# A change to a kernel

A Trainium2 kernel in raw Bass. Each change is traced through the code before it is run; then its result is given, and at the end why.

## The kernel

This version passes the check below. Parts that the changes do not touch are left out, as marked.

~~~python
from contextlib import ExitStack
import concourse.bass as bass
from concourse import mybir
F32 = mybir.dt.float32
F32R = mybir.dt.float32r
I32 = mybir.dt.int32
ALU = mybir.AluOpType
ACT = mybir.ActivationFunctionType
AX_X, AX_XY = mybir.AxisListType.X, mybir.AxisListType.XY
P = 128
MASKED = 1.0e30
EPS = 1.0e-5
# ... lines 13 to 17 left out
TAKES = {
    "pre_load": ("adj", "x", "pre_pen"), "post_load": ("adj", "post_pen", "adjf"),
    "att_xt": ("light", "xt"), "att_scores": ("light",),
    "att_pt": ("light",), "att_pv": ("light",),
# ... lines 22 to 28 stand in the diff
}
def takes(step):
# ... lines 31 to 34 left out
    if name == "att_scores" and (a[0] == "pre" or a[2] == 0):
        out.append(a[0] + "_t")
    if name in ("att_pt", "att_pv", "att_exp"):
# ... lines 38 to 44 stand in the diff
    if name == "att_norm" and a[0] == "pre" and (a[1] % 2 == 1 or a[1] == 0):
        out.append("x1")
    return out
HALF = """
# ... lines 49 to 56 stand in the diff
gru_z(0,0,0)
gru_in(0,0,0)  att_pt(pre,1,0,1)  pre_load(1,1)  gru_new(-1,1,1)
gru_hn(0,0,1)  gru_split(-1,1)  att_wh(post,-2,0,0)  att_wh(post,-2,0,1)  rel_h1(-2,1)  att_pv(pre,1,0)  gru_turn(-1,1,0)
# ... lines 60 to 78 left out
gru_hn(0,1,0)  att_scores(post,-2,1,0)
gru_rzh(0,1,0)  att_norm(pre,1,1)  gru_fin(-1,0)  gru_nodes0(1)  att_xt(pre,2,0)  att_norm(post,-2,0)  att_prob(post,-2,1)
        gru_fin(-1,1)
# ... lines 82 to 88 stand in the diff
"""
FIRST = """
prep_first()  load_first()  pre_load(0)  load_ih()  att_xt(pre,0)  pre_load(1)  att_wh(pre,0,0)  att_wh(pre,0,1)
        att_scores(pre,0,0)  load_hh()  att_scores(pre,0,1)  att_xt(pre,1)  prep_ih(0)  att_prob(pre,0)  prep_ih(1)
        prep_ih(2)  prep_bias()  att_pt(pre,0,0)  prep_wl(0)  att_pt(pre,0,1)  prep_wl(1)  prep_wl(2)  att_wh(pre,1,0)
        scan(0)  prep_mul(0,0)  scan(1)  load_wl()  scan(2)  att_wh(pre,1,1)  prep_w3()  att_scores(pre,1,0)  att_pv(pre,0)
# ... lines 95 to 103 stand in the diff
gru_z(0,0,0)
gru_in(0,0,0)  scan(7)  scan(8)  gru_n(0,0,0)
gru_hn(0,0,1)  post_load(0)  att_res(pre,1)  gru_new(0,0,0)  att_prob(pre,2)  scan(9)  scan(10)
# ... lines 107 to 109 left out
gru_in(0,0,1)  att_pt(pre,2,0)  att_pt(pre,2,1)  scan(11)  pre_load(3)  att_xt(pre,3)  scan(12)  gru_n(0,0,1)  gru_new(0,0,1)
        gru_split(0,0)  scan(13)  att_pv(pre,2)  gru_turn(0,0,1)  att_exp(pre,2)  gru_load(1)  att_wh(pre,3,0)  att_res(pre,2)
        att_wh(pre,3,1)
gru_agg(0,1,0)
gru_agg(0,1,1)
# ... lines 115 to 129 stand in the diff
gru_z(1,0,0)
gru_in(1,0,0)  scan(24)  att_pt(pre,3,0)  att_pt(pre,3,1)  scan(25)  scan(26)  gru_n(1,0,0)  gru_turn(0,1,1)
gru_hn(1,0,1)
# ... lines 133 to 150 left out
gru_hn(1,1,0)  gru_new(0,2,0)  gru_n(0,2,1)  gru_new(0,2,1)
gru_rzh(1,1,0)  att_xt(pre,5)  att_pv(pre,4)  gru_fin(0,1)
gru_r(1,1,0)  att_exp(pre,4)  att_wh(pre,5,0)  att_norm(pre,3)  scan(29)  att_res(pre,4)  att_norm(pre,4)  att_wh(pre,5,1)
# ... lines 154 to 160 stand in the diff
gru_agg(2,0,0)
gru_agg(2,0,1)  att_scores(pre,5,1)  rel_split(0)  rel_adjt(0)
"""
LAST = """
rel_mask(-4)  gru_new(-2,1,0)
gru_hn(-1,0,0)
gru_rzh(-1,0,0)
gru_r(-1,0,0)  gru_n(-2,1,1)  gru_new(-2,1,1)
# ... lines 169 to 228 left out
def placed(step, t, halves):
    name, a = step[0], step[1:]
# ... lines 231 to 237 stand in the diff
def program_order(halves):
    def from_end(step):
        name, a = step[0], step[1:]
        at = 1 if name.startswith("att") else 0
        return (name,) + a[:at] + (a[at] + (halves if name.startswith("gru") else 2 * halves - 2),) + a[at + 1:]
    first, last = steps_of(FIRST), [from_end(s) for s in steps_of(LAST)]
# ... lines 244 to 256 left out
def bass_gnn_stack(nc, x, adj, L0_gnn_W, L0_gnn_a_src, L0_gnn_a_dst, L1_gnn_weight, L1_gnn_w_ih,
                   L1_gnn_w_hh, L1_gnn_b_ih, L1_gnn_b_hh, L2_gnn_adj, L2_gnn_weight, L2_gnn_bias,
                   L3_gnn_W, L3_gnn_a, out):
    B, N, D = x.shape
    R = L2_gnn_weight.shape[0]
    H0, F0 = L0_gnn_a_src.shape
    C = D // P
    G3 = 3 * D
    NL = L1_gnn_weight.shape[0]
# ... lines 266 to 273 left out
    with ExitStack() as ctx:
        def sb(name, shape, dt=F32):
            return ctx.enter_context(nc.sbuf_tensor(name, shape, dt))
        def sem(name):
            return ctx.enter_context(nc.semaphore(name))
        psum = ctx.enter_context(nc.psum_tensor("psum", [P, 8, 512], F32))
        ident = sb("ident", [P, P])
        whh_h, whh_l = sb("whh_h", [P, C, G3], F32R), sb("whh_l", [P, C, G3], F32R)
        wc_h, wc_l = sb("wc_h", [P, NL, C, G3], F32R), sb("wc_l", [P, NL, C, G3], F32R)
        w0_h, w0_l = sb("w0_h", [P, C, D + 2 * H0], F32R), sb("w0_l", [P, C, D + 2 * H0], F32R)
# ... lines 284 to 292 left out
        aug0, aug3 = sb("aug0", [P, C, 2 * H0]), sb("aug3", [P, C, 2])
# ... lines 294 to 296 left out
        with ExitStack() as early:
# ... lines 298 to 302 left out
            w0_raw, w3_raw = tmp("w0_raw", [P, C, D]), tmp("w3_raw", [P, C, D])
            a_src, a_dst, prod = tmp("a_src", [P, D]), tmp("a_dst", [P, D]), tmp("prod", [P, C, D])
# ... lines 305 to 311 left out
        ht = [None, sb("ht1", [P, C, 4 * P])]
        adj_t, hr_t = sb("adj_t", [P, 2 * P]), sb("hr_t", [P, C, 2 * P])
        y_t = [None, None] + [sb(f"y_t{i}", [P, 2, D]) for i in (2, 3)]
        x1 = [None] + [sb(f"x1{i}", [P, 4, D]) for i in (1, 2)]
# ... lines 316 to 319 left out
        x1[0], ht[0], y_t[0] = sb("x10", [P, 4, D]), sb("ht0", [P, C, 4 * P]), sb("y_t0", [P, 2, D])
# ... lines 321 to 328 left out
        x2_h, x2_l = sb("x2_h", [P, 2, D], F32R), sb("x2_l", [P, 2, D], F32R)
        adj_f = sb("adj_f", [P, 2, P])
# ... lines 331 to 337 stand in the diff
        ag_h, ag_l = sb("ag_h", [P, C, 4 * P], F32R), sb("ag_l", [P, C, 4 * P], F32R)
        Y_OF = {"pre": 0, "post": 1}
# ... lines 340 to 375 left out
        s_adjg, s_edges, s_adjf = sem("adjg_loaded"), sem("edges_ready"), sem("adjf_ready")
        s_stats, s_mom, s_eps, s_rstd, s_minus, s_shift = ([sem(f"{n}{i}") for i in range(4)]
                                                  for n in ("stats_ready", "moments_ready", "eps_added", "rstd_ready", "minus_ready", "shift_ready"))
        s_x1, s_x2 = sem("x1_ready"), sem("x2_ready")
        s_adjt_ps, s_adjt, s_mt1, s_mtr = sem("adjt_psum"), sem("adjt_ready"), sem("mask1_ready"), sem("maskr_ready")
        s_x2h, s_x2l, s_x2b = sem("x2_high"), sem("x2_low"), sem("x2_biased")
        s_h1_ps, s_h1h, s_h1l = sem("h1_psum"), sem("h1_high"), sem("h1_low")
# ... lines 383 to 389 stand in the diff
        s_ag_ps, s_ag_h, s_ag_l = sem("agg_psum"), sem("agg_high"), sem("agg_low")
        s_ph, s_pr, s_pz, s_pi = sem("hn_psum"), sem("r_psum"), sem("z_psum"), sem("in_psum")
# ... lines 392 to 397 left out
        s_id0, s_id = sem("ident_zeroed"), sem("ident_ready")
# ... lines 399 to 405 stand in the diff
        s_scan, s_top, s_top_ps, s_topT, s_others = sem("parts_scanned"), sem("tops_joined"), sem("top_turned"), sem("top_joined"), sem("others_ready")
        block = ctx.enter_context(nc.Block())
        LIGHT, PREP = psum[:, 0:4, :], psum[:, 4:8, :]
# ... lines 409 to 421 left out
        def units(k):
            return [u for u in (2 * k - 1, 2 * k) if 0 <= u < UNITS]
        def half_of(u):
            return (u + 1) // 2
        def place_of(u):
            return (u + 1) % 2
        def graphs(k):
            return slice(2 * place_of(units(k)[0]), 2 * place_of(units(k)[-1]) + 2)
        def nodes_of(k):
            return slice(graphs(k).start * P, graphs(k).stop * P)
        def each(k):
# ... lines 433 to 438 stand in the diff
            n = uses[(resource,) + step]
            return n % SLOTS[resource], n // SLOTS[resource]
        def slot(resource, *step):
            return ring(resource, *step)[0]
# ... lines 443 to 450 left out
        def last_read(resource, name, *a):
# ... lines 452 to 470 left out
            if name.startswith("rel"):
                return {
                    ("light", "rel_adjt"): s_adjt, ("adjt", "rel_adjt"): s_mt1, ("x2s", "rel_split"): s_h1_ps,
                    ("mt", "rel_mask"): s_h1_ps, ("light", "rel_h1"): s_h1l, ("h1", "rel_h1"): s_y_ps,
                    ("light", "rel_y1"): s_rel_y, ("yr", "rel_y1"): s_x3, ("light", "rel_rest"): s_rested,
                    ("x3", "rel_norm"): LAY["post"].min_ready,
# ... lines 477 to 490 stand in the diff
                return s_scan, a[0] + 1
# ... lines 492 to 495 left out
        def take(eng, resource, *step):
            n = uses[(resource,) + step]
            if n >= SLOTS[resource]:
                eng.wait_ge(*last_read(resource, *takers[resource][n - SLOTS[resource]]))
            return n % SLOTS[resource]
# ... lines 501 to 508 left out
        def _(sp):
# ... lines 510 to 516 left out
            def gru_load(k):
# ... lines 518 to 531 left out
            def scan(n):
                i = take(sp, "scan", "scan", n)
                size = B // SCANS
                sp.dma_start(parts[i][:], adj[n * size:(n + 1) * size].rearrange("g n m -> n g m")).then_inc(s_part[i], 16)
# ... lines 536 to 539 left out
        def _(pe):
            mm, turn = nc.tensor.matmul, nc.tensor.transpose
# ... lines 542 to 572 left out
            def prep_mul(l, j):
                i = take(pe, "prep", "prep_mul", l, j)
                prepped(pe, "prep_wl", l)
                prepped(pe, "prep_ih", j)
                for n, c in enumerate((j,) if j < C else range(C)):
                    cols = slice(0, 2 * D) if j < C else slice(2 * D, G3)
                    dst = PREP[:, i, :] if j < C else PREP[:, i, n * D:(n + 1) * D]
                    for e in range(C):
                        last = mm(dst, wlT[:, l, e, c * P:(c + 1) * P], ihT[:, e, cols], start=(e == 0), stop=(e == C - 1))
                last.then_inc(s_prep_ps, 1)
# ... lines 583 to 588 left out
            def att_xt(kind, u):
                L, i = LAY[kind], take(pe, "light", "att_xt", kind, u)
                if kind == "pre":
                    if u == 0:
                        pe.wait_ge(s_id, 1)
# ... lines 594 to 599 left out
                for c in range(C):
                    for q in range(2):
                        last = turn(LIGHT[:, i, (2 * c + q) * P:(2 * c + q + 1) * P], src[:, q, c * P:(c + 1) * P], ident[:])
                last.then_inc(L.xt_psum, 1)
            def att_wh(kind, u, q):
# ... lines 605 to 611 stand in the diff
                                              for c in range(C)]).then_inc(L.wh_psum, 1)
            def att_scores(kind, u, q):
                L, i = LAY[kind], take(pe, "light", "att_scores", kind, u, q)
                w = slot("wh", "att_wh", kind, u, 0)
                pe.wait_ge(L.wh_ready, 2 * u + (q if kind == "pre" else 1) + 1)
                cells = [(q, h) for h in range(L.heads)] if kind == "pre" else [(0, 0), (1, 0)]
                for k, (g, h) in enumerate(cells):
                    col = D + L.heads + h
                    last = turn(LIGHT[:, i, k * P:(k + 1) * P], wh[w][:, g, col:col + 1].to_broadcast([P, P]), ident[:])
                last.then_inc(L.sc_psum, 1)
# ... lines 622 to 628 left out
            def att_pv(kind, u):
# ... lines 630 to 632 left out
                for q in range(2):
                    for h in range(L.heads):
                        pi = slot(kind + "_pt", "att_pt", kind, u, q if kind == "pre" else 0)
                        at = (q * L.heads + h) * L.f
# ... lines 637 to 639 left out
            def rel_adjt(u):
                i = take(pe, "light", "rel_adjt", u)
                pe.wait_ge(s_adjf, u + 1)
                for q in range(2):
                    last = turn(LIGHT[:, i, q * P:(q + 1) * P], adj_f[:, q, :], ident[:])
                last.then_inc(s_adjt_ps, 1)
            def neighbours(dst, mask):
                for c in range(C):
                    for q in range(2):
                        at = (2 * c + q) * P
# ... lines 650 to 657 left out
            def rel_y1(u):
# ... lines 659 to 662 left out
                for q in range(2):
                    rows = slice(q * P, (q + 1) * P)
# ... lines 665 to 667 left out
            def rel_rest(u):
# ... lines 669 to 671 left out
                with pe.If(any_other > 0):
                    for r in range(2, R + 1):
# ... lines 674 to 677 left out
                        neighbours(LIGHT[:, i, :], mt1).then_inc(s_hr_ps, 1)
                        pe.wait_ge(s_hr, n)
                        for q in range(2):
                            for c in range(C):
# ... lines 682 to 704 stand in the diff
            def rows_of(gate, c):
                return slice(gate * D + c * P, gate * D + (c + 1) * P)
# ... lines 707 to 710 left out
                return last
            def gru_hn(k, l, c):
# ... lines 713 to 719 stand in the diff
                accumulate(HN_PS[:, nodes_of(k)], gate_terms(rows_of(2, c), whh_h, whh_l, ht_h[k % 2], ht_l[k % 2], nodes_of(k)), True, True).then_inc(s_ph, 1)
            def gru_rzh(k, l, c):
                after(pe, s_r, half_of_turn(k, l, c) - 1)
                accumulate(R_PS[:, nodes_of(k)], gate_terms(rows_of(0, c), whh_h, whh_l, ht_h[k % 2], ht_l[k % 2], nodes_of(k)), True, False)
                after(pe, s_z, half_of_turn(k, l, c) - 1)
# ... lines 725 to 731 stand in the diff
            def gru_in(k, l, c):
                after(pe, s_t2, half_of_turn(k, l, c) - 1)
                accumulate(IN_PS[:, nodes_of(k)], gate_terms(rows_of(2, c), wc_h[:, l], wc_l[:, l], ag_h, ag_l, nodes_of(k)), True, True).then_inc(s_pi, 1)
# ... lines 735 to 740 left out
            def gru_turn(k, l, hf):
                pe.wait_ge(s_hnew, half_of_turn(k, l, 1))
                turn_back(take(pe, "light", "gru_turn", k, l, hf), k, hf, s_nd_ps)
            def gru_fin(k, hf):
                pe.wait_ge(s_hnew, half_of_turn(k, NL - 1, 1))
                turn_back(take(pe, "light", "gru_fin", k, hf), k, hf, s_fin_ps)
# ... lines 747 to 753 stand in the diff
            f = nc.scalar.activation
            any_other = None
            with nc.allow_non_contiguous_dma(reason="a few bias columns and broadcast rows, once"):
                act.dma_start(a_src[:], L0_gnn_a_src.rearrange("(a h) f -> a (h f)", a=1).broadcast_to([P, D])).then_inc(s_arows, 16)
                act.dma_start(a_dst[:], L0_gnn_a_dst.rearrange("(a h) f -> a (h f)", a=1).broadcast_to([P, D])).then_inc(s_arows, 16)
# ... lines 759 to 763 left out
            def learn():
                nonlocal any_other
                act.wait_ge(s_others, 1)
# ... lines 767 to 775 stand in the diff
                prepped(act, "prep_w3")
                f(w3_h[:, :, 0:D], w3T[:], ACT.Copy).then_inc(s_last_hi, 1)
                act.wait_ge(s_last_pr, 4)
                f(w3_h[:, :, D:D + 2], aug3[:], ACT.Copy).then_inc(s_last_hi, 1)
            def high(dst, src, *step, scale=1.0):
                act.wait_ge(s_prep_ps, PIECES.index(step) + 1)
                f(dst, src, ACT.Copy, scale=scale).then_inc(s_prep_hi, 1)
# ... lines 783 to 791 left out
            def prep_mul(l, j):
                i = slot("prep", "prep_mul", l, j)
                high(columns(wc_h[:, l], j), bank_columns(i, j), "prep_mul", l, j)
# ... lines 795 to 799 left out
            def att_wh(kind, u, q):
                L, i = LAY[kind], slot("light", "att_wh", kind, u, q)
                if q == 0:
                    take(act, "wh", "att_wh", kind, u, 0)
                w = slot("wh", "att_wh", kind, u, 0)
                act.wait_ge(L.wh_psum, 2 * u + q + 1)
                f(wh[w][:, q, 0:L.cols], LIGHT[:, i, 0:L.cols], ACT.Copy).then_inc(L.wh_ready, 1)
            def att_scores(kind, u, q):
                L, i = LAY[kind], slot("light", "att_scores", kind, u, q)
                w = slot("wh", "att_wh", kind, u, 0)
                ti = take(act, kind + "_t", "att_scores", kind, u, q)
                act.wait_ge(L.sc_psum, L.qs * u + q + 1)
                cells = [(q, h) for h in range(L.heads)] if kind == "pre" else [(0, 0), (1, 0)]
                for k, (g, h) in enumerate(cells):
                    f(L.scores[ti][:, k, :], LIGHT[:, i, k * P:(k + 1) * P], ACT.Identity,
                      bias=wh[w][:, g, D + h:D + h + 1]).then_inc(L.shifted, 1)
# ... lines 816 to 836 left out
            def rel_adjt(u):
                i = slot("light", "rel_adjt", u)
                take(act, "adjt", "rel_adjt", u)
                act.wait_ge(s_adjt_ps, u + 1)
                f(adj_t[:], LIGHT[:, i, 0:2 * P], ACT.Copy).then_inc(s_adjt, 1)
            def rel_split(u):
                take(act, "x2s", "rel_split", u)
                b, at = half_of(u) % 2, 2 * place_of(u)
                act.wait_ge(s_x2, u + 1)
                f(x2_h[:], x2[b][:, at:at + 2, :], ACT.Copy).then_inc(s_x2h, 1)
            def rel_h1(u):
# ... lines 848 to 850 left out
                f(h1_h[:].rearrange("p c n -> p (c n)"), LIGHT[:, i, :], ACT.Copy).then_inc(s_h1h, 1)
            def rel_rest(u):
                i = slot("light", "rel_rest", u)
                with act.If(any_other > 0):
# ... lines 855 to 869 stand in the diff
                    act.wait_ge(s_bias, 3)
                act.wait_ge(s_ph, half_of_turn(k, l, c))
                after(act, s_n, half_of_turn(k, l, c) - 2)
                f(g_hn[c][:, nodes_of(k)], HN_PS[:, nodes_of(k)], ACT.Identity, bias=bias_hn[:, c:c + 1]).then_inc(s_hnb, 1)
            def gru_r(k, l, c):
                act.wait_ge(s_pr, half_of_turn(k, l, c))
                after(act, s_t1, half_of_turn(k, l, c) - 1)
                f(g_r[:, nodes_of(k)], R_PS[:, nodes_of(k)], ACT.Tanh, bias=bias_rz[:, c:c + 1], scale=0.5).then_inc(s_r, 1)
            def gru_z(k, l, c):
                act.wait_ge(s_pz, half_of_turn(k, l, c))
                f(g_z[c][:, nodes_of(k)], Z_PS[:, nodes_of(k)], ACT.Tanh, bias=bias_rz[:, 2 + c:3 + c], scale=0.5).then_inc(s_z, 1)
            def gru_n(k, l, c):
                act.wait_ge(s_t2, half_of_turn(k, l, c))
                after(act, s_hnew, half_of_turn(k, l, c) - 1)
                f(g_n[:, nodes_of(k)], g_hn[c][:, nodes_of(k)], ACT.Tanh, bias=bias_in[:, c:c + 1]).then_inc(s_n, 1)
            def gru_turn(k, l, hf):
# ... lines 886 to 889 left out
                f(hn_h[:, 2 * hf:2 * hf + 2, :].rearrange("p q d -> p (q d)"), LIGHT[:, i, :], ACT.Copy).then_inc(s_nd_h, 1)
            def scale_rows(yi, uses, dst, semaphore):
# ... lines 892 to 898 left out
            def gru_norm(k, hf):
# ... lines 900 to 902 left out
            def att_store(kind, u):
                act.wait_ge(s_outn, u + 1)
                act.dma_start(out[2 * u:2 * u + 2].rearrange("g n d -> n g d"), out_t[:]).then_inc(s_out, 16)
# ... lines 906 to 912 stand in the diff
            tt, stt, ts = nc.vector.tensor_tensor, nc.vector.scalar_tensor_tensor, nc.vector.tensor_scalar
# ... lines 914 to 918 left out
            def scan(n):
                i, rounds = ring("scan", "scan", n)
                dve.wait_ge(s_part[i], 16 * (rounds + 1))
                nc.vector.tensor_reduce(tops[:, n:n + 1], parts[i][:], AX_XY, ALU.max).then_inc(s_scan, 1)
            def flag():
# ... lines 924 to 926 left out
                nc.vector.tensor_reduce(topT[:], LIGHT[0:1, slot("light", "flag"), 0:P], AX_X, ALU.max).then_inc(s_topT, 1)
                dve.wait_ge(s_topT, 1)
                ts(others[:], topT[:], 2.0, None, ALU.is_ge).then_inc(s_others, 1)
            def score_columns(aug, rows, heads, w, scratch, semaphore):
                for k, a in enumerate(rows):
                    if k:
                        dve.wait_ge(semaphore, 2 * k)
                    stt(scratch[:], w[:], -ALPHA, a.unsqueeze(1).to_broadcast([P, C, D]), ALU.mult, ALU.mult).then_inc(semaphore, 1)
                    dve.wait_ge(semaphore, 2 * k + 1)
                    nc.vector.tensor_reduce(aug[:, :, k * heads:(k + 1) * heads], scratch[:].rearrange("p c (h f) -> p c h f", h=heads),
                                            AX_X, ALU.add).then_inc(semaphore, 1)
# ... lines 938 to 948 stand in the diff
                prepped(dve, "prep_w3")
                dve.wait_ge(s_lrows, 48)
                dve.wait_ge(s_last, 1)
                score_columns(aug3, (a3[:, 0:D], a3[:, D:2 * D]), 1, w3T, wr1_raw, s_last_pr)
                dve.wait_ge(s_last_hi, 2)
                tt(w3_l[:, :, 0:D], w3T[:], w3_h[:, :, 0:D].bitcast(F32), ALU.subtract).then_inc(s_last, 1)
                dve.wait_ge(s_last_hi, 3)
                tt(w3_l[:, :, D:D + 2], aug3[:], w3_h[:, :, D:D + 2].bitcast(F32), ALU.subtract).then_inc(s_last, 1)
            def prep_hh(j):
                i = slot("prep", "prep_hh", j)
                dve.wait_ge(s_prep_hi, PIECES.index(("prep_hh", j)) + 1)
                stt(columns(whh_l, j), bank_columns(i, j), 1.0 if j < C else 0.5, columns(whh_h, j).bitcast(F32),
                    ALU.mult, ALU.subtract).then_inc(s_prep_lo, 1)
# ... lines 962 to 970 left out
            def prep_mul(l, j):
                i = slot("prep", "prep_mul", l, j)
                dve.wait_ge(s_prep_hi, PIECES.index(("prep_mul", l, j)) + 1)
                tt(columns(wc_l[:, l], j), bank_columns(i, j), columns(wc_h[:, l], j).bitcast(F32), ALU.subtract).then_inc(s_prep_lo, 1)
# ... lines 975 to 986 left out
            def att_scores(kind, u, q):
# ... lines 988 to 1011 left out
            def att_pv(kind, u):
# ... lines 1013 to 1046 left out
            def att_norm(kind, u):
                yi = Y_OF[kind]
                if kind == "pre":
                    k, at = half_of(u), 2 * place_of(u)
# ... lines 1051 to 1061 left out
            def rel_y1(u):
# ... lines 1063 to 1065 left out
                b, at = half_of(u) % 2, 2 * place_of(u)
                dve.wait_ge(s_y_ps, u + 1)
                dve.wait_ge(s_x2b, u + 1)
                tt(y_t[yi][:], LIGHT[:, i, :].rearrange("p (q d) -> p q d", q=2), x2[b][:, at:at + 2, :], ALU.add).then_inc(s_rel_y, 1)
            def rel_rest(u):
# ... lines 1071 to 1073 left out
                with dve.If(any_other > 0):
                    for r in range(2, R + 1):
                        n = (R - 1) * u + r - 1
                        dve.wait_ge(s_yr_ps, n)
                        tt(y_t[2][:], LIGHT[:, i, :].rearrange("p (q d) -> p q d", q=2), y_t[2][:], ALU.add).then_inc(s_yr, 1)
# ... lines 1079 to 1081 left out
                row_moments(2, u)
            def gru_nodes0(k):
# ... lines 1084 to 1098 stand in the diff
                dve.wait_ge(s_r, half_of_turn(k, l, c))
                stt(g_hn[c][:, nodes_of(k)], g_r[:, nodes_of(k)], 1.0, g_hn[c][:, nodes_of(k)], ALU.add, ALU.mult).then_inc(s_t1, 1)
            def gru_in(k, l, c):
                n = half_of_turn(k, l, c)
                dve.wait_ge(s_t1, n)
                dve.wait_ge(s_pi, n)
                tt(g_hn[c][:, nodes_of(k)], IN_PS[:, nodes_of(k)], g_hn[c][:, nodes_of(k)], ALU.add).then_inc(s_t2, 1)
            def gru_new(k, l, c):
# ... lines 1107 to 1109 left out
                stt(ht[k % 2][:, c, nodes_of(k)], g_z[c][:, nodes_of(k)], 1.0, ht[k % 2][:, c, nodes_of(k)], ALU.add, ALU.mult).then_inc(s_e, 1)
                dve.wait_ge(s_e, n)
                dve.wait_ge(s_n, n)
                stt(ht[k % 2][:, c, nodes_of(k)], ht[k % 2][:, c, nodes_of(k)], 0.5, g_n[:, nodes_of(k)], ALU.mult, ALU.add).then_inc(s_hnew, 1)
            def gru_split(k, l):
                dve.wait_ge(s_hnew, half_of_turn(k, l, 1))
                nc.vector.tensor_copy(ht_h[k % 2][:, :, nodes_of(k)], ht[k % 2][:, :, nodes_of(k)]).then_inc(s_ht_h, 1)
            def gru_turn(k, l, hf):
                i = slot("light", "gru_turn", k, l, hf)
                dve.wait_ge(s_nd_h, turned_back(k, l, hf))
                rows = slice(2 * hf, 2 * hf + 2)
                tt(hn_l[:, rows, :].rearrange("p q d -> p (q d)"), LIGHT[:, i, :], hn_h[:, rows, :].rearrange("p q d -> p (q d)").bitcast(F32),
                   ALU.subtract).then_inc(s_nd_l, 1)
            def gru_fin(k, hf):
# ... lines 1124 to 1127 left out
                tt(y_t[yi][:], LIGHT[:, i, :].rearrange("p (q d) -> p q d", q=2), x1[k % 3][:, 2 * hf:2 * hf + 2, :], ALU.add).then_inc(s_fin_y, 1)
                dve.wait_ge(s_fin_y, 2 * k + hf)
                row_moments(3, 2 * k - 1 + hf)
# ... lines 1131 to 1137 stand in the diff
        def _(pool):
            ts, tt = nc.gpsimd.tensor_scalar, nc.gpsimd.tensor_tensor
            any_other = None
            nc.gpsimd.memset(ident[:], 0.0).then_inc(s_id0, 1)
# ... lines 1142 to 1147 stand in the diff
                nonlocal any_other
                pool.wait_ge(s_others, 1)
                any_other = pool.value_load(others[0:1, 0:1], min_val=0, max_val=1)
            def load(u, kind):
# ... lines 1152 to 1160 left out
                ts(L.pen[pi][:], adj_i[i][:], 0, MASKED, ALU.is_le, ALU.mult).then_inc(L.pen_ready, 1)
# ... lines 1162 to 1176 left out
            def rel_rest(u):
                with pool.If(any_other > 0):
                    for r in range(2, R + 1):
# ... lines 1180 to 1185 left out
                        ts(mt1[:].rearrange("p q n -> p (q n)"), adj_t[:], float(r), None, ALU.is_equal).then_inc(s_mtr, 1)
                    pool.wait_ge(s_hr_ps, n)
                one_over_deviation(2, u)
            def rel_split(u):
                b, at = half_of(u) % 2, 2 * place_of(u)
                if u == 0:
                    pool.wait_ge(s_lrows, 48)
                pool.wait_ge(s_x2h, u + 1)
                rows = x2[b][:, at:at + 2, :]
                tt(x2_l[:], rows, x2_h[:].bitcast(F32), ALU.subtract).then_inc(s_x2l, 1)
                pool.wait_ge(s_x2l, u + 1)
                tt(rows, rows, bias_rel[:].unsqueeze(1).to_broadcast([P, 2, D]), ALU.add).then_inc(s_x2b, 1)
# ... lines 1198 to 1206 stand in the diff
            def gru_split(k, l):
                pool.wait_ge(s_ht_h, 2 * k + l + 1)
                tt(ht_l[k % 2][:, :, nodes_of(k)], ht[k % 2][:, :, nodes_of(k)], ht_h[k % 2][:, :, nodes_of(k)].bitcast(F32), ALU.subtract).then_inc(s_ht_l, 1)
            def gru_n(k, l, c):
                n = half_of_turn(k, l, c)
                pool.wait_ge(s_n, n)
                tt(ht[k % 2][:, c, nodes_of(k)], ht[k % 2][:, c, nodes_of(k)], g_n[:, nodes_of(k)], ALU.subtract).then_inc(s_d, 1)
# ... lines 1214 to 1236 left out
~~~

## The check

Each version is built for the chip and then run in the instruction-level simulator with its race detector on. The run must end, and the outputs must be finite and agree with the reference within bounds. A version can fail by a data race, a semaphore race, a deadlock, NaN or inf, wrong values, a read of memory that it has not written, or a refusal by the build. The simulator fills memory that was never written with NaN and refuses most reads of bytes that still belong to an earlier tile.

## Change 1, to the kernel above

~~~diff
--- before.py
+++ after.py
@@ -22,7 +22,7 @@
     "rel_adjt": ("light", "adjt"), "rel_split": ("x2s",), "rel_mask": ("mt",),
     "rel_h1": ("light", "h1"), "rel_y1": ("light", "yr"),
     "rel_rest": ("light",), "rel_norm": ("x3",),
-    "gru_load": ("adjg",), "gru_nodes0": ("nodes",), "gru_turn0": ("light",),
+    "gru_load": ("adjg",), "gru_nodes0": ("nodes",), "gru_first": ("light",),
     "gru_agg": ("light",), "gru_turn": ("light",), "gru_fin": ("light", "yf"),
     "prep_hh": ("prep",), "prep_ih": ("prep",), "prep_wl": ("prep",), "prep_w3": ("prep",), "prep_mul": ("prep",),
     "scan": ("scan",), "flag": ("light",),
@@ -38,7 +38,7 @@
         out.append(a[0] + {"att_pt": "_pt", "att_pv": "_hn", "att_exp": "_y"}[name])
     if name == "gru_turn" and (a[2] == 0 or a[0] == 0):
         out.append("nodes")
-    if name == "gru_agg" and a[2] == 0:
+    if name == "gru_agg" and a[2] == 0 or name == "gru_first" and a[1] == 0 and (a[2] == 0 or a[0] == 0):
         out.append("agg")
     if name == "att_norm" and a[0] == "post":
         out.append("out")
@@ -49,8 +49,8 @@
 rel_h1(-2,0)
 gru_z(-1,1,1)
 gru_in(-1,1,1)  rel_split(-2,1)  rel_adjt(-2,1)  rel_y1(-2,0)  rel_rest(-2,0)
-gru_agg(0,0,0)
-gru_agg(0,0,1)  att_scores(pre,1,0,0)  att_scores(pre,1,0,1)  att_store(post,-3,0)
+gru_first(0,0,0)  gru_first(0,0,1)
+gru_first(0,1,0)  gru_first(0,1,1)  att_scores(pre,1,0,0)  att_scores(pre,1,0,1)  att_store(post,-3,0)
 gru_hn(0,0,0)  rel_norm(-2,0)  gru_new(-1,1,0)  rel_mask(-2,1)
 gru_rzh(0,0,0)  att_prob(pre,1,0)  att_xt(post,-2,0)
 gru_r(0,0,0)  gru_n(-1,1,1)  att_pt(pre,1,0,0)
@@ -82,7 +82,7 @@
 gru_r(0,1,0)  gru_norm(-1,0)
 gru_z(0,1,0)  att_pt(post,-2,1,0)
 gru_in(0,1,0)
-gru_hn(0,1,1)  att_wh(pre,2,0,0)  att_wh(pre,2,0,1)  rel_split(-1,0)  att_pv(post,-2,1)  gru_turn0(1,0)  gru_turn0(1,1)
+gru_hn(0,1,1)  att_wh(pre,2,0,0)  att_wh(pre,2,0,1)  rel_split(-1,0)  att_pv(post,-2,1)
         gru_norm(-1,1)  rel_adjt(-1,0)  rel_mask(-1,0)  post_load(-1,1)  gru_n(0,1,0)  att_exp(post,-2,1)  att_res(post,-2,1)
 gru_rzh(0,1,1)
 gru_r(0,1,1)
@@ -95,9 +95,9 @@
         att_scores(pre,1,1)  att_exp(pre,0)  att_res(pre,0)  prep_mul(0,1)  prep_mul(0,2)  load_rest()  att_prob(pre,1)
         prep_mul(1,0)  prep_mul(1,1)  scan(3)  scan(4)  prep_mul(1,2)  att_pt(pre,1,0)  pre_load(2)  att_pt(pre,1,1)  scan(5)
         prep_hh(0)  prep_hh(1)  scan(6)  att_norm(pre,0)  att_xt(pre,2)  prep_mul(2,0)  prep_mul(2,1)  prep_hh(2)  gru_load(0)
-        gru_nodes0(0)  gru_turn0(0,0)  gru_turn0(0,1)  att_pv(pre,1)  prep_mul(2,2)
-gru_agg(0,0,0)
-gru_agg(0,0,1)  att_wh(pre,2,0)  att_wh(pre,2,1)  att_scores(pre,2,0)
+        gru_nodes0(0)    att_pv(pre,1)  prep_mul(2,2)
+  gru_first(0,0,1)
+  gru_first(0,1,1)  att_wh(pre,2,0)  att_wh(pre,2,1)  att_scores(pre,2,0)
 gru_hn(0,0,0)  att_scores(pre,2,1)  att_exp(pre,1)
 gru_rzh(0,0,0)
 gru_r(0,0,0)
@@ -115,15 +115,15 @@
 gru_hn(0,1,0)  scan(14)  scan(15)
 gru_rzh(0,1,0)  att_norm(pre,2)
 gru_r(0,1,0)
-gru_z(0,1,0)  scan(16)  scan(17)  gru_nodes0(1)  gru_turn0(1,0)
-gru_in(0,1,0)  gru_turn0(1,1)
+gru_z(0,1,0)  scan(16)  scan(17)  gru_nodes0(1)
+gru_in(0,1,0)
 gru_hn(0,1,1)  att_scores(pre,3,0)
 gru_rzh(0,1,1)  gru_n(0,1,0)  gru_new(0,1,0)
 gru_r(0,1,1)
 gru_z(0,1,1)  att_scores(pre,3,1)
 gru_in(0,1,1)
-gru_agg(1,0,0)
-gru_agg(1,0,1)
+gru_first(1,0,0)  gru_first(1,0,1)
+gru_first(1,1,0)  gru_first(1,1,1)
 gru_hn(1,0,0)  scan(18)  scan(19)  scan(20)  gru_n(0,1,1)  gru_new(0,1,1)  gru_split(0,1)  att_prob(pre,3)
 gru_rzh(1,0,0)  pre_load(4)
 gru_r(1,0,0)  scan(21)  scan(22)  scan(23)  att_xt(pre,4)
@@ -154,7 +154,7 @@
 gru_z(1,1,0)  gru_norm(0,1)  gru_load(2)
 gru_in(1,1,0)
 gru_hn(1,1,1)
-gru_rzh(1,1,1)  gru_nodes0(2)  gru_turn0(2,0)  scan(30)  gru_turn0(2,1)  gru_n(1,1,0)
+gru_rzh(1,1,1)  gru_nodes0(2)   scan(30)   gru_n(1,1,0)
 gru_r(1,1,1)  att_scores(pre,5,0)  scan(31)
 gru_z(1,1,1)
 gru_in(1,1,1)
@@ -231,7 +231,7 @@
     kind, a = (a[:1], a[1:]) if name.startswith("att") else ((), a)
     k = t + a[0]
     if name.startswith("gru"):
-        gone = name in ("gru_turn", "gru_fin", "gru_norm") and (k, a[-1]) in ((0, 0), (halves - 1, 1))
+        gone = name in ("gru_first", "gru_turn", "gru_fin", "gru_norm") and (k, a[-1]) in ((0, 0), (halves - 1, 1))
         return [] if gone or not 0 <= k < halves else [(name, k) + a[1:]]
     u = 2 * k - 1 + a[1]
     return [(name,) + kind + (u,) + a[2:]] if 0 <= u < 2 * halves - 2 else []
@@ -331,7 +331,7 @@
         mt1 = sb("mt1", [P, 2, P], F32R)
         h1_h, h1_l = sb("h1_h", [P, C, 2 * P], F32R), sb("h1_l", [P, C, 2 * P], F32R)
         adj_g = sb("adj_g", [P, 4, P], I32)
-        edges = [sb(f"edges{b}", [P, 4, P], F32R) for b in range(2)]
+        edges = sb("edges", [P, 9, P], F32R)
         ht_h = [sb(f"ht_h{b}", [P, C, 4 * P], F32R) for b in range(2)]
         ht_l = [sb(f"ht_l{b}", [P, C, 4 * P], F32R) for b in range(2)]
         hn_h, hn_l = sb("hn_h", [P, 4, D], F32R), sb("hn_l", [P, 4, D], F32R)
@@ -383,7 +383,8 @@
         s_y_ps, s_rel_y = sem("rel_psum"), sem("rel_y_ready")
         s_hr_ps, s_hr, s_yr_ps, s_yr = sem("hr_psum"), sem("hr_ready"), sem("rest_psum"), sem("rest_added")
         s_x3, s_outn, s_out = sem("x3_ready"), sem("out_ready"), sem("out_stored")
-        s_turn_ps, s_ht0, s_ht0_h, s_ht0_l = sem("turned_psum"), sem("ht_first"), sem("ht_first_high"), sem("ht_first_low")
+        s_first_ps, s_first_ht, s_first_ag = sem("first_psum"), sem("first_state"), sem("first_agg_high")
+        s_first_h, s_first_l, s_unit = sem("first_state_high"), sem("first_lows"), sem("unit_edges")
         s_ht_h, s_ht_l = sem("ht_high"), sem("ht_low")
         s_nd0_h, s_nd0_l = sem("nodes_first_high"), sem("nodes_first_low")
         s_nd_ps, s_nd_h, s_nd_l = sem("nodes_psum"), sem("nodes_high"), sem("nodes_low")
@@ -399,7 +400,7 @@
         s_w0, s_hh, s_ih, s_wl, s_w3, s_wr, s_wrs = (sem(f"{n}_loaded") for n in ("w0", "w_hh", "w_ih", "w_layers", "w3", "w_rel1", "w_rest"))
         s_arows, s_brows, s_lrows = sem("a_rows_loaded"), sem("b_rows_loaded"), sem("late_rows_loaded")
         s_prep_ps, s_prep_hi, s_prep_lo = sem("prep_psum"), sem("prep_high"), sem("prep_low")
-        s_first_hi, s_first_pr, s_first = sem("first_high"), sem("first_products"), sem("first_ready")
+        s_w0_hi, s_w0_pr, s_w0_split = sem("w0_high"), sem("w0_products"), sem("w0_ready")
         s_last_hi, s_last_pr, s_last = sem("last_high"), sem("last_products"), sem("last_ready")
         s_bias0, s_bias = sem("bias_summed"), sem("biases_ready")
         s_part = [sem(f"part_loaded{i}") for i in range(SLOTS["scan"])]
@@ -433,6 +434,14 @@
             return range(graphs(k).start, graphs(k).stop)
         def turned_back(k, l, hf):
             return 2 * units(k)[0] + l * len(units(k)) + (2 * k - 1 + hf - units(k)[0]) + 1
+        def block_of(k, q):
+            return q if k % 2 == 0 else 5 + q
+        def firsts_done(k, c, p):
+            return 2 * units(k)[0] + c * len(units(k)) + (2 * k - 1 + p - units(k)[0]) + 1
+        def all_firsts(k):
+            return 2 * units(k)[-1] + 2
+        def agg_done(k, l, c):
+            return 2 * (2 * k + l - 1) + c + 1
         def half_of_turn(k, l, c):
             return 2 * turn_of(k, l) + c + 1
         def ring(resource, *step):
@@ -477,14 +486,14 @@
                 }[resource, name], a[0] + 1
             if name == "gru_load":
                 return s_edges, a[0] + 1
-            if name == "gru_turn0":
-                return s_ht0_l, 2 * a[0] + a[1] + 1
+            if name == "gru_first":
+                return (s_first_l, firsts_done(*a)) if resource == "light" else (s_pi, half_of_turn(a[0], 0, 1))
             if name == "gru_nodes0":
-                return s_ag_ps, half_of_turn(a[0], 0, 1)
+                return s_first_ps, all_firsts(a[0])
             if name == "gru_agg":
-                return (s_ag_l, half_of_turn(*a)) if resource == "light" else (s_pi, half_of_turn(a[0], a[1], 1))
+                return (s_ag_l, agg_done(*a)) if resource == "light" else (s_pi, half_of_turn(a[0], a[1], 1))
             if name == "gru_turn":
-                return (s_nd_l, turned_back(*a)) if resource == "light" else (s_ag_ps, half_of_turn(a[0], a[1] + 1, 1))
+                return (s_nd_l, turned_back(*a)) if resource == "light" else (s_ag_ps, agg_done(a[0], a[1] + 1, 1))
             if name.startswith("prep"):
                 return s_prep_lo, PIECES.index((name,) + a) + 1
             if name == "scan":
@@ -605,7 +614,7 @@
                 L, i = LAY[kind], take(pe, "light", "att_wh", kind, u, q)
                 if q == 0:
                     if u == 0:
-                        pe.wait_ge(*((s_first, 2) if kind == "pre" else (s_last, 3)))
+                        pe.wait_ge(*((s_w0_split, 2) if kind == "pre" else (s_last, 3)))
                     pe.wait_ge(L.xt_low, u + 1)
                 rows = slice(q * P, (q + 1) * P)
                 three(LIGHT[:, i, 0:L.cols], [((xt_h[:, c, rows], xt_l[:, c, rows]), (L.w_h[:, c, :], L.w_l[:, c, :]))
@@ -682,23 +691,26 @@
                                 last = mm(LIGHT[:, i, q * D:(q + 1) * D], hr_t[:, c, q * P:(q + 1) * P], wrs[:, r - 2, c, :],
                                           start=(c == 0), stop=(c == C - 1))
                         last.then_inc(s_yr_ps, 1)
-            def gru_turn0(k, c):
-                i = take(pe, "light", "gru_turn0", k, c)
-                pe.wait_ge(s_x1, units(k)[-1] + 1)
-                for q in each(k):
-                    last = turn(LIGHT[:, i, q * P:(q + 1) * P], x1[k % 3][:, q, c * P:(c + 1) * P], ident[:])
-                last.then_inc(s_turn_ps, 1)
+            def gru_first(k, c, p):
+                i = take(pe, "light", "gru_first", k, c, p)
+                pe.wait_ge(s_nd0_l, k + 1)
+                pe.wait_ge(s_edges, k + 1)
+                pe.wait_ge(s_unit, 1)
+                for n in range(2):
+                    q = 2 * p + n
+                    at = block_of(k, q)
+                    both = edges[:, at:5:4 - at, :] if k % 2 == 0 else edges[:, 4:at + 1:at - 4, :]
+                    dst = LIGHT[:, i, n * 2 * P:(n + 1) * 2 * P].rearrange("p (b t) -> p b t", b=2)
+                    mm(dst, hn_h[:, q, c * P:(c + 1) * P], both, start=True, stop=False)
+                    last = mm(dst, hn_l[:, q, c * P:(c + 1) * P], both, start=False, stop=True)
+                last.then_inc(s_first_ps, 1)
             def gru_agg(k, l, c):
                 i = take(pe, "light", "gru_agg", k, l, c)
-                if l == 0:
-                    pe.wait_ge(s_nd0_l, k + 1)
-                    pe.wait_ge(s_edges, k + 1)
-                else:
-                    pe.wait_ge(s_nd_l, turned_back(k, l - 1, 0 if k else 1) + len(units(k)) - 1)
+                pe.wait_ge(s_nd_l, turned_back(k, l - 1, 0 if k else 1) + len(units(k)) - 1)
                 for q in each(k):
                     dst = LIGHT[:, i, q * P:(q + 1) * P]
-                    mm(dst, hn_h[:, q, c * P:(c + 1) * P], edges[k % 2][:, q, :], start=True, stop=False)
-                    last = mm(dst, hn_l[:, q, c * P:(c + 1) * P], edges[k % 2][:, q, :], start=False, stop=True)
+                    mm(dst, hn_h[:, q, c * P:(c + 1) * P], edges[:, block_of(k, q), :], start=True, stop=False)
+                    last = mm(dst, hn_l[:, q, c * P:(c + 1) * P], edges[:, block_of(k, q), :], start=False, stop=True)
                 last.then_inc(s_ag_ps, 1)
             def gate_terms(rows, w_h, w_l, m_h, m_l, cols):
                 return [((w_h[:, k, rows], w_l[:, k, rows]), (m_h[:, k, cols], m_l[:, k, cols])) for k in range(C)]
@@ -713,7 +725,7 @@
                 if l == 0:
                     if k == 0:
                         pe.wait_ge(s_prep_lo, len(PIECES))
-                    pe.wait_ge(s_ht0_l, 2 * k + 2)
+                    pe.wait_ge(s_first_l, all_firsts(k))
                 else:
                     pe.wait_ge(s_ht_l, 2 * k + l)
                 after(pe, s_hnb, half_of_turn(k, l, c) - 1)
@@ -725,7 +737,7 @@
                 accumulate(Z_PS[:, nodes_of(k)], gate_terms(rows_of(1, c), whh_h, whh_l, ht_h[k % 2], ht_l[k % 2], nodes_of(k)), True, False)
             def gru_r(k, l, c):
                 if c == 0:
-                    pe.wait_ge(s_ag_l, half_of_turn(k, l, 1))
+                    pe.wait_ge(*((s_ag_l, agg_done(k, l, 1)) if l else (s_first_l, all_firsts(k))))
                 accumulate(R_PS[:, nodes_of(k)], gate_terms(rows_of(0, c), wc_h[:, l], wc_l[:, l], ag_h, ag_l, nodes_of(k)), False, True).then_inc(s_pr, 1)
             def gru_z(k, l, c):
                 accumulate(Z_PS[:, nodes_of(k)], gate_terms(rows_of(1, c), wc_h[:, l], wc_l[:, l], ag_h, ag_l, nodes_of(k)), False, True).then_inc(s_pz, 1)
@@ -747,7 +759,7 @@
             walk(pe, {"learn": learn, "flag": flag, "prep_hh": prep_hh, "prep_ih": prep_ih, "prep_wl": prep_wl,
                       "prep_w3": prep_w3, "prep_mul": prep_mul, "att_xt": att_xt, "att_wh": att_wh, "att_scores": att_scores, "att_pt": att_pt, "att_pv": att_pv,
                       "rel_adjt": rel_adjt, "rel_h1": rel_h1, "rel_y1": rel_y1, "rel_rest": rel_rest,
-                      "gru_turn0": gru_turn0, "gru_agg": gru_agg, "gru_hn": gru_hn, "gru_rzh": gru_rzh, "gru_r": gru_r,
+                      "gru_first": gru_first, "gru_agg": gru_agg, "gru_hn": gru_hn, "gru_rzh": gru_rzh, "gru_r": gru_r,
                       "gru_z": gru_z, "gru_in": gru_in, "gru_turn": gru_turn, "gru_fin": gru_fin})
         @block.scalar
         def _(act):
@@ -767,9 +779,9 @@
                 any_other = act.value_load(others[0:1, 0:1], min_val=0, max_val=1)
             def prep_first():
                 act.wait_ge(s_w0, 16)
-                f(w0_h[:, :, 0:D], w0_raw[:], ACT.Copy).then_inc(s_first_hi, 1)
-                act.wait_ge(s_first_pr, 4)
-                f(w0_h[:, :, D:D + 2 * H0], aug0[:], ACT.Copy).then_inc(s_first_hi, 1)
+                f(w0_h[:, :, 0:D], w0_raw[:], ACT.Copy).then_inc(s_w0_hi, 1)
+                act.wait_ge(s_w0_pr, 4)
+                f(w0_h[:, :, D:D + 2 * H0], aug0[:], ACT.Copy).then_inc(s_w0_hi, 1)
             def prep_last():
                 act.wait_ge(s_wr, 16)
                 f(wr1_h[:], wr1_raw[:], ACT.Copy).then_inc(s_last_hi, 1)
@@ -855,15 +867,23 @@
                     for r in range(2, R + 1):
                         act.wait_ge(s_hr_ps, (R - 1) * u + r - 1)
                         f(hr_t[:].rearrange("p c n -> p (c n)"), LIGHT[:, i, :], ACT.Copy).then_inc(s_hr, 1)
-            def gru_turn0(k, c):
-                i = slot("light", "gru_turn0", k, c)
-                act.wait_ge(s_turn_ps, 2 * k + c + 1)
-                f(ht[k % 2][:, c, nodes_of(k)], LIGHT[:, i, nodes_of(k)], ACT.Copy).then_inc(s_ht0, 1)
+            def shares(i, k):
+                bank = LIGHT[:, i, :].rearrange("p (n b t) -> p n b t", n=2, b=2)
+                return (bank[:, :, 0, :], bank[:, :, 1, :]) if k % 2 == 0 else (bank[:, :, 1, :], bank[:, :, 0, :])
+            def gru_first(k, c, p):
+                i = slot("light", "gru_first", k, c, p)
+                if c == 0 and p == place_of(units(k)[0]):
+                    take(act, "agg", "gru_first", k, c, p)
+                aggregate, state = shares(i, k)
+                cols = slice(2 * p * P, (2 * p + 2) * P)
+                act.wait_ge(s_first_ps, firsts_done(k, c, p))
+                f(ht[k % 2][:, c, cols].rearrange("p (n t) -> p n t", n=2), state, ACT.Copy).then_inc(s_first_ht, 1)
+                f(ag_h[:, c, cols].rearrange("p (n t) -> p n t", n=2), aggregate, ACT.Copy).then_inc(s_first_ag, 1)
             def gru_agg(k, l, c):
                 i = slot("light", "gru_agg", k, l, c)
                 if c == 0:
                     take(act, "agg", "gru_agg", k, l, c)
-                act.wait_ge(s_ag_ps, half_of_turn(k, l, c))
+                act.wait_ge(s_ag_ps, agg_done(k, l, c))
                 f(ag_h[:, c, nodes_of(k)], LIGHT[:, i, nodes_of(k)], ACT.Copy).then_inc(s_ag_h, 1)
             def gru_hn(k, l, c):
                 if k == 0 and l == 0:
@@ -906,7 +926,7 @@
             walk(act, {"learn": learn, "prep_first": prep_first, "prep_last": prep_last, "prep_hh": prep_hh, "prep_ih": prep_ih,
                        "prep_wl": prep_wl, "prep_w3": prep_w3, "prep_mul": prep_mul, "att_store": att_store, "att_xt": att_xt, "att_wh": att_wh, "att_scores": att_scores, "att_prob": att_prob, "att_pt": att_pt, "att_exp": att_exp,
                        "rel_adjt": rel_adjt, "rel_split": rel_split, "rel_h1": rel_h1, "rel_rest": rel_rest,
-                       "gru_turn0": gru_turn0, "gru_agg": gru_agg, "gru_hn": gru_hn, "gru_r": gru_r, "gru_z": gru_z,
+                       "gru_first": gru_first, "gru_agg": gru_agg, "gru_hn": gru_hn, "gru_r": gru_r, "gru_z": gru_z,
                        "gru_n": gru_n, "gru_turn": gru_turn, "rel_norm": rel_norm, "gru_norm": gru_norm})
         @block.vector
         def _(dve):
@@ -938,11 +958,11 @@
             def prep_first():
                 dve.wait_ge(s_w0, 16)
                 dve.wait_ge(s_arows, 32)
-                score_columns(aug0, (a_src[:], a_dst[:]), H0, w0_raw, prod, s_first_pr)
-                dve.wait_ge(s_first_hi, 1)
-                tt(w0_l[:, :, 0:D], w0_raw[:], w0_h[:, :, 0:D].bitcast(F32), ALU.subtract).then_inc(s_first, 1)
-                dve.wait_ge(s_first_hi, 2)
-                tt(w0_l[:, :, D:D + 2 * H0], aug0[:], w0_h[:, :, D:D + 2 * H0].bitcast(F32), ALU.subtract).then_inc(s_first, 1)
+                score_columns(aug0, (a_src[:], a_dst[:]), H0, w0_raw, prod, s_w0_pr)
+                dve.wait_ge(s_w0_hi, 1)
+                tt(w0_l[:, :, 0:D], w0_raw[:], w0_h[:, :, 0:D].bitcast(F32), ALU.subtract).then_inc(s_w0_split, 1)
+                dve.wait_ge(s_w0_hi, 2)
+                tt(w0_l[:, :, D:D + 2 * H0], aug0[:], w0_h[:, :, D:D + 2 * H0].bitcast(F32), ALU.subtract).then_inc(s_w0_split, 1)
             def prep_last():
                 dve.wait_ge(s_last_hi, 1)
                 tt(wr1_l[:], wr1_raw[:], wr1_h[:].bitcast(F32), ALU.subtract).then_inc(s_last, 1)
@@ -1084,15 +1104,23 @@
                 take(dve, "nodes", "gru_nodes0", k)
                 dve.wait_ge(s_x1, units(k)[-1] + 1)
                 nc.vector.tensor_copy(hn_h[:, graphs(k), :], x1[k % 3][:, graphs(k), :]).then_inc(s_nd0_h, 1)
-            def gru_turn0(k, c):
-                i = slot("light", "gru_turn0", k, c)
-                dve.wait_ge(s_ht0, 2 * k + c + 1)
-                nc.vector.tensor_copy(ht_h[k % 2][:, c, nodes_of(k)], ht[k % 2][:, c, nodes_of(k)]).then_inc(s_ht0_h, 1)
-                dve.wait_ge(s_ht0_h, 2 * k + c + 1)
-                tt(ht_l[k % 2][:, c, nodes_of(k)], LIGHT[:, i, nodes_of(k)], ht_h[k % 2][:, c, nodes_of(k)].bitcast(F32), ALU.subtract).then_inc(s_ht0_l, 1)
+            def gru_first(k, c, p):
+                i = slot("light", "gru_first", k, c, p)
+                bank = LIGHT[:, i, :].rearrange("p (n b t) -> p n b t", n=2, b=2)
+                aggregate, state = (bank[:, :, 0, :], bank[:, :, 1, :]) if k % 2 == 0 else (bank[:, :, 1, :], bank[:, :, 0, :])
+                cols = slice(2 * p * P, (2 * p + 2) * P)
+                n = firsts_done(k, c, p)
+                def pair(t):
+                    return t[:, c, cols].rearrange("p (n t) -> p n t", n=2)
+                dve.wait_ge(s_first_ht, n)
+                nc.vector.tensor_copy(ht_h[k % 2][:, c, cols], ht[k % 2][:, c, cols]).then_inc(s_first_h, 1)
+                dve.wait_ge(s_first_ag, n)
+                tt(pair(ag_l), aggregate, pair(ag_h).bitcast(F32), ALU.subtract)
+                dve.wait_ge(s_first_h, n)
+                tt(pair(ht_l[k % 2]), state, pair(ht_h[k % 2]).bitcast(F32), ALU.subtract).then_inc(s_first_l, 1)
             def gru_agg(k, l, c):
                 i = slot("light", "gru_agg", k, l, c)
-                dve.wait_ge(s_ag_h, half_of_turn(k, l, c))
+                dve.wait_ge(s_ag_h, agg_done(k, l, c))
                 tt(ag_l[:, c, nodes_of(k)], LIGHT[:, i, nodes_of(k)], ag_h[:, c, nodes_of(k)].bitcast(F32), ALU.subtract).then_inc(s_ag_l, 1)
             def gru_z(k, l, c):
                 dve.wait_ge(s_hnb, half_of_turn(k, l, c))
@@ -1131,7 +1159,7 @@
             walk(dve, {"learn": learn, "scan": scan, "flag": flag, "prep_first": prep_first, "prep_last": prep_last, "prep_hh": prep_hh,
                        "prep_ih": prep_ih, "prep_wl": prep_wl, "prep_w3": prep_w3, "prep_mul": prep_mul, "prep_bias": prep_bias, "att_xt": att_xt, "att_scores": att_scores, "att_pt": att_pt, "att_pv": att_pv,
                        "att_res": att_res, "att_norm": att_norm, "rel_h1": rel_h1, "rel_y1": rel_y1,
-                       "rel_rest": rel_rest, "gru_nodes0": gru_nodes0, "gru_turn0": gru_turn0,
+                       "rel_rest": rel_rest, "gru_nodes0": gru_nodes0, "gru_first": gru_first,
                        "gru_agg": gru_agg, "gru_z": gru_z, "gru_in": gru_in, "gru_new": gru_new, "gru_split": gru_split, "gru_turn": gru_turn,
                        "gru_fin": gru_fin})
         @block.gpsimd
@@ -1142,6 +1170,8 @@
             pool.wait_ge(s_id0, 1)
             nc.gpsimd.affine_select(out=ident[:], in_=ident[:], compare_op=ALU.not_equal, fill=1.0,
                                     base=0, pattern=[[-1, P]], channel_multiplier=1).then_inc(s_id, 1)
+            pool.wait_ge(s_id, 1)
+            nc.gpsimd.tensor_copy(edges[:, 4, :], ident[:]).then_inc(s_unit, 1)
             nc.gpsimd.memset(mhalf[:], -0.5).then_inc(s_half, 1)
             pool.wait_ge(s_half, 1)
             def learn():
@@ -1198,9 +1228,10 @@
             def gru_load(k):
                 pool.wait_ge(s_adjg, 16 * (k + 1))
                 if k >= 2:
-                    pool.wait_ge(s_ag_ps, half_of_turn(k - 2, NL - 1, 1))
+                    pool.wait_ge(s_ag_ps, agg_done(k - 2, NL - 1, 1))
                 stand(pool)
-                ts(edges[k % 2][:, graphs(k), :], adj_g[:, graphs(k), :], 0, 1, ALU.is_equal, ALU.is_lt).then_inc(s_edges, 1)
+                rows = slice(block_of(k, graphs(k).start), block_of(k, graphs(k).stop))
+                ts(edges[:, rows, :], adj_g[:, graphs(k), :], 0, 1, ALU.is_equal, ALU.is_lt).then_inc(s_edges, 1)
             def gru_nodes0(k):
                 pool.wait_ge(s_nd0_h, k + 1)
                 tt(hn_l[:, graphs(k), :], x1[k % 3][:, graphs(k), :], hn_h[:, graphs(k), :].bitcast(F32), ALU.subtract).then_inc(s_nd0_l, 1)
~~~

### Trace

1. Hunks in order.
   - Tables: `gru_turn0` becomes `gru_first(k,c,p)`, which takes "light" and, for its first piece, "agg".
   - Schedules: both `gru_turn0` steps and the l=0 `gru_agg` steps give way to `gru_first`. `placed` drops (0,p=0) and (halves-1,p=1).
   - `edges`: two [P,4,P] tiles become one [P,9,P], with block 4 for the identity.
   - Semaphores: four removed, six added, and the `s_first*` weight names become `s_w0_*`.
   - Helpers: `block_of`, `firsts_done`, `all_firsts`, `agg_done`. `last_read` is rewritten with them.
   - PE, ACT and DVE bodies of `gru_first`; `gru_agg` counts; waits in `gru_hn` and `gru_r`.
   - Pool: an identity copy into `edges[:, 4, :]` at the block's start; `gru_load` writes the new rows.

2. Slices of `both`.
   - Even k: at=0 gives 0:5:4 = {0,4}; at=1 gives 1:5:3 = {1,4}; at=2 gives {2,4}; at=3 gives {3,4}.
   - Odd k: at=5 gives 4:6:1 = {4,5}; at=6 gives 4:7:2 = {4,6}; at=7 gives {4,7}; at=8 gives 4:9:4 = {4,8}.
   - For even k the aggregate is b=0 and the state b=1; for odd k they are swapped. `shares` and the DVE expression say the same.

3. PSUM. Each n writes 256 fp32 columns and two n fill one 2 KiB bank. The second `start=True` clears the bits of the whole bank, but the n=0 group has already had both its matmuls, so nothing is overwritten that still accumulates. Moving size is 256, below 512. Both operands are F32R. The state now comes from hn_h + hn_l times one, so it keeps the high and the low part; the values stay close.

4. Counts of `firsts_done`. k=0: units [0], p=1; c=0 gives 0+0+0+1=1, c=1 gives 2; `all_firsts(0)`=2. k=1: units [1,2]; (c0,p0)=3, (c0,p1)=4, (c1,p0)=5, (c1,p1)=6; `all_firsts(1)`=6. In the last half only p=0 exists and units has one member, so the count advances by 2. The issue order in the schedule, c outer and p inner, matches.

5. Counts of `agg_done`. The l>0 order is (0,1),(0,2),(1,1),(1,2),(2,1). Values: (0,1)=1,2; (0,2)=3,4; (1,1)=5,6. The HALF order (0,0),(-1,2),(0,1) keeps this. `gru_load(2)` waits for `agg_done(0,2,1)`=4, produced before it in FIRST.

6. "agg" take. The table lists c==0 and (p==0 or k==0). ACT takes at c==0 and p==place_of(units(k)[0]), which is 1 for k=0 and 0 otherwise. The registered steps agree. Release is `s_pi` at `half_of_turn(k,0,1)`, after every matmul that reads ag for that turn.

7. "nodes" take. `gru_turn(0,0,1)` waits for `s_first_ps`>=2. `gru_nodes0(1)` waits for `agg_done(0,1,1)`=2. `gru_turn(0,1,1)` waits for 6, and stands after `gru_first(1,1,1)` in every queue. No cycle.

8. Removed waits. PE `gru_turn0` waited for `s_x1`. Now DVE `gru_nodes0` waits for it, Pool waits `s_nd0_h`, PE waits `s_nd0_l`; this carries x1. Writers of ht, ht_h and ht_l[k%2] come after PE matmuls that follow, in PE order, every PE use of half k-2; the Trainium skill's TensorE page says MATMULs start and complete in program order.

9. Bank use between ACT and DVE. ACT reads the state, then the aggregate, and increments `s_first_ag`. DVE waits for `s_first_ht` and `s_first_ag` before it touches LIGHT. PE reuses the bank only after `s_first_l`, incremented by the last DVE read. No collision.

10. The `ag_l` subtraction has no increment. Is PE's read of ag_l ordered? The next subtraction carries `s_first_l` on the same DVE. The Trainium skill's PSUM page says VectorE's queue is strict FIFO, and its VectorE page adds that a DRAIN is not a data-visibility fence for a same-engine read. Here an intervening semaphore wait and a later DVE op with its own completion increment stand between the write and the reader. A detector that models engine completion in order accepts this. Some doubt stays.

11. Rows written by `gru_load`. k=0: 2:4. k=1: 5:9. k=2: 0:4. Block 4 is never hit by it. A new half never touches the other parity's blocks, even when a strided read is taken as its whole span (0..4 or 4..8).

12. Block 4 itself. `nc.gpsimd.tensor_copy(edges[:, 4, :], ident[:]).then_inc(s_unit, 1)` runs at the start, after `s_id`. What else owns these bytes then? The scope `with ExitStack() as early:` holds `w0_raw`, `w3_raw`, `a_src`, `prod` and more temporaries. It closes before `ht = [None, sb("ht1", ...)]`, and `edges` is allocated after that. So later tensors reuse the early temporaries' addresses, as far as these extend.

13. Does `edges` lie inside the reused range? `gru_load` calls `stand(pool)` immediately before its write to `edges`, although `s_adjg` already orders the adj_g data and the k>=2 wait orders old edges readers. `stand`'s body is left out. Pool's `gru_load(0)` itself waits only for a DMA.

14. Counter-evidence: x1[0], ht[0] and y_t[0], needed early, are allocated after the late tensors, perhaps to lie beyond the reused range. If they do, `edges` lies beyond too. The sizes are left out, so the total cannot be formed.

15. If overlap holds: the copy at the start is unordered with the DMA loads into the raw tiles and with their readers. No wait on any load or prep stands before it; only `s_id0` and `s_id`. Two writers of the same bytes would be unordered, and the identity would also be lost. PE's `s_unit`>=1 does not help.

16. Space and semaphores: edges grows 4096 to 4608 bytes per partition, +512; semaphores +2. Small growth. ident and edges are both SBUF, legal for GpSimd.

17. Weighing. Counts, slices, takes and banks close. The uncertain places are the unguarded early write to `edges[:, 4, :]` and the unincremented `ag_l` write. The first is the riskier: no wait on any load or prep stands before it. The forecast is a data race at that copy, with a pass possible if the temporaries end below `edges`.

Verdict before the run: it fails with a data race (chance of passing: 45 in 100).

### Result

The version deadlocked.

~~~text
DeadlockException: Deadlock detected!
simulate(): machine quiescent with 28 timeline(s) still parked — deadlock:
  core 0 I-1512: parked on SemWait { wait: SyncWait { sync_type: semaphore, id: 202, ant_name: Some("nodes_low"), wait_mode: sem_ge_imm, wait_value: Some(6), wait_reg: None }, receive_overhead_ns: 29 }
  core 0 I-154: parked on SemWait { wait: SyncWait { sync_type: semaphore, id: 116, ant_name: Some("first_min_ready"), wait_mode: sem_ge_imm, wait_value: Some(6), wait_reg: None }, receive_overhead_ns: 0 }
  core 0 I-23415: parked on SemWait { wait: SyncWait { sync_type: semaphore, id: 203, ant_name: Some("agg_psum"), wait_mode: sem_ge_imm, wait_value: Some(7), wait_reg: None }, receive_overhead_ns: 8 }
[cut]
~~~

## Trying a fix

No step found this; step 1 wrongly says all l=0 `gru_agg` steps gave way. `FIRST` still ends with `gru_agg(2,0,0)` and `gru_agg(2,0,1)`. In the new PE body, `turned_back(2,-1,0)` is 6-2+0+1=5, and adding `len(units(2))-1` gives 6: the parked `nodes_low` wait. ACT's `agg_done(2,0,0)`=2*3+1=7: the parked `agg_psum` wait. `nodes_low` reaches 6 only by `gru_turn(1,1,1)`, which `HALF` places later, so PE cannot reach it. `first_min_ready` 6 is likely a follower; the message is cut. The change set this off by dropping the l=0 branch while keeping these two lines. The end of `FIRST` can supply half 2's four pieces, c outer and p inner; bringing back an l=0 branch would go against the fusion. No other printed l=0 `gru_agg` remains.

~~~diff
--- before.py
+++ after.py
@@ -159,6 +159,6 @@
 gru_z(1,1,1)
 gru_in(1,1,1)
-gru_agg(2,0,0)
-gru_agg(2,0,1)  att_scores(pre,5,1)  rel_split(0)  rel_adjt(0)
+gru_first(2,0,0)  gru_first(2,0,1)
+gru_first(2,1,0)  gru_first(2,1,1)  att_scores(pre,5,1)  rel_split(0)  rel_adjt(0)
 """
 LAST = """
~~~

PE then waits only for `nodes0(2)` and the edges of half 2, both placed earlier. Its pieces count 7 to 10, which is `all_firsts(2)`, and `agg_psum` 7 and 8 fall to `gru_agg(1,2,c)` again. Open risks are the left-out joining of `FIRST` and `HALF`, a race at the early identity copy, and the `ag_l` write without an increment. The stopped run had already passed those last two places, so a pass is more likely than not. Chance of passing: 77 in 100.

The patched version passed the check.

The run confirms that the two stale lines were the fault; the patched version was not run on a chip. The patch cures it and completes the change, giving up nothing. "PE then waits only for `nodes0(2)` and the edges of half 2" is false: `gru_first` also takes a "light" slot and waits for `s_unit`. The `HALF` line that places `gru_turn(1,1,1)` is left out; that it comes later follows from its wait on `s_hnew` for (1,1,1), which needs `gru_in(1,1,1)`, the step directly before the two stale lines. The `ag_l` subtraction still lacks an increment; it was not tested alone.

## Why change 1 failed

The deciding lines are in the code. Each engine meets its waits in program order, so a wait that can be satisfied only through later work of the same queue never ends. The Trainium skill's page on debugging hangs lists unsatisfiable semaphore waits as a cause, so a chip would hang too (not run). Before the change, the l=0 branch of `gru_agg` waited for `s_nd0_l` and `s_edges`, both supplied by steps placed earlier.

The trace in hindsight. Step 1 went wrong: "the l=0 `gru_agg` steps give way to `gru_first`" was assumed for every half. The hunks replace them for halves 0 and 1 and in `HALF`, but the last `FIRST` hunk ends at `gru_in(1,1,1)`, and the kernel prints `gru_agg(2,0,0)` right after it. Looking for every remaining `gru_agg(` with layer 0 would have shown it.

Step 5 then counted "The l>0 order" only. Including (2,0) gives 7 and 8, the same numbers as (1,2), a visible clash. Step 4 gave no `all_firsts(2)` = 10 and did not ask who supplies it: `gru_hn(2,0,0)` needs that count, while halves 0 and 1 supply 6. Step 7's "No cycle" rested on halves 0 and 1, and step 17's "Counts, slices, takes and banks close" carried these gaps over.

Steps 12, 13 and 15 made a possible race out of an assumed address overlap, and step 17 forecast it, although step 14 had named the evidence against it. The patched version keeps the same `s_unit` copy and passed, so the simulator showed no such race there. It also keeps the `ag_l` write without an increment from step 10, and the simulator accepted that too; neither case was run on a chip.

To carry over. When a hand-written schedule's step is replaced by another and its old body is narrowed, search every schedule string, unchanged lines included, for remaining calls with the dropped arguments, and evaluate their waits against what has been issued by then.
